# A change to a kernel

A Trainium2 kernel in raw Bass. Each change is traced through the code before it is run; then its result is given, and at the end why.

## The inputs

From the reference program:

~~~python
kernel_name = 'mk_decoder_preln_d4_seqx_r4_a9b01e'
~~~

The reference program's inputs, by name, type and shape:

~~~text
x: float32 [16, 112, 256]
ctx_768: float32 [16, 375, 192]
mask_BxS2_bf1: bool [16, 375]
L0_attn_mu_x: float32 [256]
L0_attn_W_x1: float32 [160, 256]
L0_attn_W_x2: float32 [256, 160]
L0_attn_x_bias: float32 [5, 256]
L0_attn_W_r: float32 [128, 256]
L0_attn_W_k: float32 [128, 256]
L0_attn_W_v: float32 [256, 256]
L0_attn_W_g: float32 [256, 256]
L0_attn_A_w: float32 [64, 256]
L0_attn_B_w: float32 [128, 64]
L0_attn_b_w: float32 [128]
L0_attn_bonus: float32 [4, 32]
L0_attn_gn_weight: float32 [256]
L0_attn_gn_bias: float32 [256]
L0_attn_W_o: float32 [256, 256]
L0_xattn_Wq: float32 [256, 256]
L0_xattn_bq: float32 [256]
L0_xattn_Wk: float32 [192, 256]
L0_xattn_bk: float32 [256]
L0_xattn_Wv: float32 [192, 256]
L0_xattn_bv: float32 [256]
L0_xattn_Wo: float32 [256, 256]
L0_xattn_bo: float32 [256]
L0_ffn_router_w: float32 [256, 8]
L0_ffn_w1: float32 [256, 1024]
L0_ffn_b1: float32 [1024]
L0_ffn_w2: float32 [1024, 256]
L0_ffn_b2: float32 [256]
L1_attn_pre_norm_w: float32 [256]
L1_attn_in_proj_w: float32 [768, 256]
L1_attn_short_w: float32 [768, 1, 3]
L1_attn_short_b: float32 [768]
L1_attn_log_poles: float32 [256, 16, 1]
L1_attn_residues: float32 [256, 16]
L1_attn_D_skip: float32 [256]
L1_attn_out_proj_w: float32 [256, 256]
L1_attn_post_norm_w: float32 [256]
L1_attn_l1_w: float32 [672, 256]
L1_attn_l2_w: float32 [672, 256]
L1_attn_l3_w: float32 [256, 672]
L1_xattn_Wq: float32 [256, 512]
L1_xattn_Wk: float32 [192, 512]
L1_xattn_Wv: float32 [192, 512]
L1_xattn_Wo: float32 [512, 256]
L1_xattn_bo: float32 [256]
L1_ffn_W1: float32 [8, 256, 1024]
L1_ffn_b1: float32 [8, 1024]
L1_ffn_W2: float32 [8, 512, 256]
L1_ffn_b2: float32 [8, 256]
L1_ffn_Wr: float32 [256, 8]
L1_ffn_br: float32 [8]
L2_attn_qkv_w: float32 [768, 256]
L2_attn_qkv_b: float32 [768]
L2_attn_kn_g: float32 [16]
L2_attn_kn_b: float32 [16]
L2_attn_vn_g: float32 [16]
L2_attn_vn_b: float32 [16]
L2_attn_temperature: float32 [16, 1, 1]
L2_attn_attn_bias: float32 [16, 16, 16]
L2_attn_p1_w: float32 [256, 256]
L2_attn_p1_b: float32 [256]
L2_attn_p2_w: float32 [256, 256]
L2_attn_p2_b: float32 [256]
L2_xattn_Wq: float32 [256, 256]
L2_xattn_Wk: float32 [192, 256]
L2_xattn_Wv: float32 [192, 256]
L2_xattn_Wo: float32 [256, 256]
L2_ffn_w_gate: float32 [8, 256]
L2_ffn_W1: float32 [8, 256, 1024]
L2_ffn_b1: float32 [8, 1024]
L2_ffn_W2: float32 [8, 1024, 256]
L2_ffn_b2: float32 [8, 256]
L3_attn_Wq: float32 [256, 256]
L3_attn_bq: float32 [256]
L3_attn_Wk: float32 [256, 256]
L3_attn_bk: float32 [256]
L3_attn_Wv: float32 [256, 256]
L3_attn_bv: float32 [256]
L3_attn_Wo: float32 [256, 256]
L3_attn_bo: float32 [256]
L3_attn_head_mask: float32 [16]
L3_xattn_Wq: float32 [256, 256]
L3_xattn_bq: float32 [256]
L3_xattn_Wk: float32 [256, 192]
L3_xattn_bk: float32 [256]
L3_xattn_Wv: float32 [256, 192]
L3_xattn_bv: float32 [256]
L3_ffn_w_gate: float32 [256, 16]
L3_ffn_w_noise: float32 [256, 16]
L3_ffn_W1: float32 [16, 256, 512]
L3_ffn_b1: float32 [16, 512]
L3_ffn_W2: float32 [16, 512, 256]
L3_ffn_b2: float32 [16, 256]
~~~

## The kernel

This version passes the check below. Parts that the changes do not touch are left out, as marked.

~~~python
from contextlib import ExitStack
import numpy as np
import concourse.bass as bass
from concourse import mybir
F32 = mybir.dt.float32
U8 = mybir.dt.uint8
ACT = mybir.ActivationFunctionType
ALU = mybir.AluOpType
AX = mybir.AxisListType
T, B, D = 112, 16, 256
N = T * B
S2, CD = 375, 192
# ... lines 13 to 23 left out
class Signal:
    def __init__(self, sem, base=HEAD):
        self.sem, self.base = sem, base
    def at(self, n):
        return self.sem, self.base + n
    def advance(self, n):
        self.base += n
class Chain:
    def __init__(self, eng, signal):
        self.eng, self.counter, self.n, self.start = eng, signal, 0, 0
    def link(self, ins):
        ins.then_inc(self.counter.sem, 1)
        self.n += 1
        self.eng.wait_ge(*self.counter.at(self.start + self.n))
# ... lines 38 to 41 left out
        self.per, self.done = per, self.start + self.n
# ... lines 43 to 47 left out
    def close(self):
        self.counter.advance(self.start + self.n)
class Core:
    def __init__(self, nc, ctx):
        self.nc, self.signals, self.tiles = nc, {}, 0
        self.X = ctx.enter_context(nc.sbuf_tensor("X", [T, B * D], F32))
        self.XT = ctx.enter_context(nc.sbuf_tensor("XT", [KP, 2, N], F32))
        self.ident = ctx.enter_context(nc.sbuf_tensor("ident", [KP, KP], F32))
        self.ps = ctx.enter_context(nc.psum_tensor("ps", [KP, 8, 512], F32))
        self.spark, self.sparks = ctx.enter_context(nc.sbuf_tensor("spark", [1, 64], F32)), 0
        for name in SIGNALS:
            self.signals[name] = Signal(ctx.enter_context(nc.semaphore(name)))
        for name in FROM_ZERO:
            self.signals[name] = Signal(ctx.enter_context(nc.semaphore(name)), 0)
    def tile(self, ctx, name, shape, dtype=F32):
        self.tiles += 1
        return ctx.enter_context(self.nc.sbuf_tensor(f"{name}_{self.tiles}", shape, dtype))
    def __getitem__(self, name):
        return self.signals[name]
    def advance(self, **events):
        for name, n in events.items():
            self.signals[name].advance(n)
# ... lines 70 to 72 left out
    def x(self, b):
        return self.X[:, bass.ds(b * D, D)]
SIGNALS = ["vec_step", "act_step", "pool_step",
           "pack_in", "const_in", "ctx_in0", "ctx_in1", "exp_in0", "exp_in1", "toep_in0", "toep_in1",
           "x_in", "x_out", "stats_done", "rstd_done", "norm_done", "norm_tr", "norm_ev",
# ... lines 78 to 85 stand in the diff
           "pv_mm", "ot_ev", "wo_mm", "res_done", "mask_done", "job_mm", "job_out", "ri_done",
# ... lines 87 to 93 stand in the diff
    def view(field, parts=None):
        off, p, cols = layout[field]
        return tile[0:(parts or p), off:off + cols]
# ... lines 97 to 99 left out
def layer_norm(k, pack=None, keep=None, rms_w=None, source=None, plain=True, ahead=None,
               meanwhile=None):
    nc = k.nc
    src = source if source is not None else k.X
    with ExitStack() as ctx:
        sb = lambda n, s: k.tile(ctx, n, s, F32)
# ... lines 106 to 111 left out
        xn = sb("ln_xn", [T, 4, D])
# ... lines 113 to 117 left out
        with nc.Block(no_gpsimd_drain=True) as block:
            @block.sync
            def _(sp):
                if pack is not None:
                    tile, dram, total = pack
                    h = total // 2
                    sp.dma_start(tile[:, 0:h], dram[:, 0:h]).then_inc(k["pack_in"].sem, 16)
                    sp.dma_start(tile[:, h:total], dram[:, h:total]).then_inc(k["pack_in"].sem, 16)
                    if ahead is not None:
                        ahead(sp)
                    sp.wait_ge(*k["pack_in"].at(32))
# ... lines 129 to 177 left out
            def _(g):
                for n in range(4 if two_pows else 2):
                    cols = slice(n % 2 * HB, (n % 2 + 1) * HB)
                    out = rstd if n < 2 else both
                    g.wait_ge(*stats.at(n + 1))
                    g.tensor_tensor(out[:, cols], tmp[:, cols], half[:, cols], ALU.pow).then_inc(rdone.sem, 1)
                if meanwhile is not None:
                    meanwhile(g)
            @block.tensor
            def _(pe):
                with pe.Fori(0, B // 4) as i:
                    for u in range(4):
                        pe.wait_ge(*ndone.at(4 * i + u + 1))
                        pe.wait_ge(*nev.at(4 * i + u - 3))
                        for c in range(2):
                            last = pe.transpose(k.ps[0:KP, u, c * T:(c + 1) * T], xn[:, u, c * KP:(c + 1) * KP],
                                                k.ident[0:T, 0:T])
                        last.then_inc(ntr.sem, 1)
# ... lines 196 to 212 left out
        k.advance(pack_in=32 if pack is not None else 0, stats_done=4 if two_pows else 2,
                  rstd_done=4 if two_pows else 2, norm_done=B, norm_tr=B, norm_ev=B)
def feed_forward(k, name, dram, layout, experts, rows, hidden, gated, act_fn, gates=None, src=None):
    nc = k.nc
    src = k.XT if src is None else src
    ring = min(hidden, 4)
# ... lines 219 to 221 left out
    pairs = max(experts // 2, 1)
# ... lines 223 to 326 left out
        k.advance(up_mm=n * hidden, up_act=n * hidden, up_used=n * hidden if gated else 0, down_mm=n,
                  down_added=n * GB, exp_in0=16 * ((experts + 1) // 2), exp_in1=16 * (experts // 2))
def router(k, E, w, bias, gates, mode):
    nc = k.nc
    with ExitStack() as ctx:
        sb = lambda n, s: k.tile(ctx, n, s, F32)
# ... lines 333 to 341 left out
        n_g = 1 if mode == "topk_sum" else E
        g3 = gates[:, :].rearrange("p (e b) -> p b e", b=B)
        with nc.Block(no_gpsimd_drain=True) as block:
# ... lines 345 to 375 left out
            def _(v):
# ... lines 377 to 404 left out
                else:
# ... lines 406 to 411 left out
                    else:
                        ch.link(v.tensor_tensor(ex[:, :, :], ex[:, :, :],
                                                inv[:, :].unsqueeze(2).broadcast_to([T, B, E]), ALU.mult))
# ... lines 415 to 457 stand in the diff
    gates = k.tile(ctx, name + "_gates", [T, spec["experts"] * B], F32)
    layer_norm(k, pack=(tile, dram, lay["_total"]))
    if spec["mode"] == "fixed":
        fixed_gates(k, gates, p("b2"))
    else:
        E = lay["router"][2] // 2
# ... lines 464 to 466 left out
    elay, edram = packs[name + "_experts"]
    feed_forward(k, name, edram, elay, spec["experts"], KP, spec["hidden"], spec["gated"], spec["act"], gates)
def fixed_gates(k, gates, b2):
    nc = k.nc
    logits = [0.0, 100.0, 0.0, 0.0]
    E = len(logits)
    with ExitStack() as ctx:
        sb = lambda n, s: k.tile(ctx, n, s, F32)
        ex = sb("fg_ex", [T, E])
        sm = sb("fg_sum", [T, 1])
        gT = sb("fg_gT", [E, T])
        br = sb("fg_b", [T, D])
        with nc.Block(no_gpsimd_drain=True) as block:
# ... lines 480 to 499 left out
            def _(act):
                act.wait_ge(*k["gate_v"].at(1))
                act.activation(ex[:, :], ex[:, :], ACT.Exp).then_inc(k["gate_a"].sem, 1)
                act.wait_ge(*k["gt_tr"].at(1))
                act.activation(gT[:, :], k.ps[0:E, 4, 0:T], ACT.Copy).then_inc(k["gt_ev"].sem, 1)
            @block.tensor
            def _(pe):
                pe.wait_ge(*k["gate_v"].at(2))
                pe.transpose(k.ps[0:E, 4, 0:T], ex[:, :], k.ident[0:T, 0:T]).then_inc(k["gt_tr"].sem, 1)
                pe.wait_ge(*k["gt_ev"].at(1))
                pe.matmul(k.ps[0:T, 6, 0:D], gT[:, :], b2, start=True, stop=True).then_inc(k["gb_mm"].sem, 1)
        k.advance(gate_v=2, gate_a=1, gt_tr=1, gt_ev=1, gb_mm=1)
# ... lines 512 to 517 left out
KT = 128
PICKS = 2
def token_tiles(E):
    return (PICKS * N + E * (KT - 1)) // KT
# ... lines 522 to 531 stand in the diff
    with ExitStack() as ctx:
        sb = lambda n, sh: k.tile(ctx, n, sh, F32)
        earlier, ones = sb("earlier", [T, T]), sb("ones", [T, T])
        chosen, slot, hit = sb("chosen", [T, E, B]), sb("slot_f", [T, E, B]), sb("hit", [T, E, B])
        total, sums = sb("total", [T, E, B]), sb("sums", [T, 2, E, B])
# ... lines 537 to 548 stand in the diff
                g.wait_ge(*s["rg_const"].at(1))
                g.affine_select(out=earlier[:, :], in_=ones[:, :], compare_op=ALU.is_gt, fill=0.0, base=0,
                                pattern=[[1, T]], channel_multiplier=-1).then_inc(s["rg_const"].sem, 1)
            @block.tensor
            def _(pe):
                pe.wait_ge(*s["rg_const"].at(2))
                pe.wait_ge(*s["rg_chosen"].at(1))
                pe.matmul(k.ps[0:T, 0, 0:E * B], earlier[:, :], flat(chosen), start=True, stop=True)
                pe.matmul(k.ps[0:T, 1, 0:E * B], ones[:, :], flat(chosen), start=True, stop=True).then_inc(
                    s["rg_counted"].sem, 1)
            @block.vector
            def _(v):
                ch = Chain(v, s["vec_step"])
                v.tensor_scalar(flat(chosen), gates[:, :], 0.0, None, ALU.is_gt).then_inc(s["rg_chosen"].sem, 1)
                v.wait_ge(*s["rg_chosen"].at(1))
# ... lines 564 to 593 left out
                ch.link(v.tensor_scalar(pick[:, 0, :], pick[:, 0, :], none, None, ALU.add))
                ch.link(v.scalar_tensor_tensor(hit[:, :, :], slot[:, :, :], 1.0, chosen[:, :, :], ALU.add,
                                               ALU.mult))
# ... lines 597 to 603 stand in the diff
                    ch.link(v.tensor_tensor(hit[:, :, :], hit[:, :, :], g3, ALU.mult))
# ... lines 605 to 629 stand in the diff
    first_cols = 2 * wide
    assert layout["w1"] == (0, KP, first_cols) and wide == 1024 and NT % 2 == 1
    rest = total - first_cols
    o2, ob = (layout[f][0] - first_cols for f in ("w2", "b1"))
    with ExitStack() as ctx:
        sb = lambda n, sh: k.tile(ctx, name + "_" + n, sh, F32)
        xs, xT = sb("xs", [KT, 2, D]), sb("xsT", [KP, 2, 2, KT])
# ... lines 637 to 642 left out
        x_in, y_out = [s["rg_in0"], s["rg_in1"]], [s["rg_out0"], s["rg_out1"]]
        def expert(eng, t):
            return nc.values_load(route.expert[0:1, bass.ds(t, 1)], engines=[eng], min_val=0,
# ... lines 646 to 689 stand in the diff
                    pe.wait_ge(*x_in[u].at(8 * (t - u) + 16))
                    pe.wait_ge(*s["rg_xT"].at(t - 1))
                    for c in range(2):
                        last = pe.transpose(k.ps[:, 4 + u, c * KT:(c + 1) * KT], xs[:, u, c * KP:(c + 1) * KP],
                                            k.ident[:, :])
                    last.then_inc(s["rg_turned"].sem, 1)
                def first_product(t, u):
                    pe.wait_ge(*s["rg_xT"].at(t + 1))
                    pe.wait_ge(*w_in[u].at(8 * (t - u) + 16))
                    pe.wait_ge(*s["rg_hT"].at(t - 1))
# ... lines 700 to 705 left out
                        last.then_inc(s["rg_up"].sem, 1)
# ... lines 707 to 714 left out
                    last.then_inc(s["rg_down"].sem, 1)
# ... lines 716 to 726 left out
            def _(act):
# ... lines 728 to 731 left out
                        s["rg_xT"].sem, 1)
                def step(t, u):
# ... lines 734 to 736 left out
                    if gated:
                        act.wait_ge(*s["rg_hT"].at(t))
                    else:
                        act.wait_ge(*s["rg_down"].at(t - 1))
                    for m in range(hidden):
                        if m == 4:
                            act.wait_ge(*s["rg_up"].at(2 * t + 2))
# ... lines 744 to 746 left out
                    last.then_inc(s["rg_first" if gated else "rg_hT"].sem, 1)
                copy_tokens(0, 0)
                in_turn(act, step)
            @block.vector
# ... lines 751 to 757 stand in the diff
                        copy_y(t - 1, 1 - u)
                    if gated:
                        e = expert(mybir.EngineType.DVE, t)
                        v.wait_ge(*s["rg_first"].at(t + 1))
                        v.wait_ge(*s["rg_up"].at(2 * t + 2))
                        v.wait_ge(*s["rg_down"].at(t - 1))
                        for m in range(hidden):
                            last = v.scalar_tensor_tensor(hT[:, u, m, :], k.ps[:, 2 * u + 1, m * KT:(m + 1) * KT],
                                                          weights[:, bass.ds(e * rest + (ob + 4 + m), 1)],
                                                          first[:, m, :], ALU.add, ALU.mult)
# ... lines 768 to 803 stand in the diff
    tile, p = pack_tile(k, ctx, name + "_pack", lay)
    elay, edram = packs[name + "_experts"]
    elay = dict(elay, _experts=E)
    first_cols, total = elay["w1"][2], elay["_total"]
    rest = total - first_cols
    weights = k.tile(ctx, name + "_weights", [KP, E * rest])
    gates = k.tile(ctx, name + "_gates", [T, E * B])
    xn = k.tile(ctx, name + "_xn", [T, B * D])
    route = Routing(k, ctx, E)
    def load_experts(sp):
        for e in range(E):
# ... lines 815 to 831 stand in the diff
    tile, p = pack_tile(k, ctx, name + "_pack", lay)
    pack = {f: p(f) for f in lay if f != "_total"}
    C = H * dh // KP
# ... lines 835 to 838 left out
    E = R // dh
# ... lines 840 to 842 left out
    TURNS = B // 2
# ... lines 844 to 847 left out
    sb = lambda n, sh, d=F32: k.tile(ctx, name + "_" + n, sh, d)
    src = sb("src", [KP, 2, 2, S2])
    KT = sb("kT", [KP, 2, C, S2])
# ... lines 851 to 871 left out
                         .broadcast_to([T, B * S2])).then_inc(s["x_in"].sem, 16)
    def constants(g):
        ch = Chain(g, s["pool_step"])
# ... lines 875 to 885 left out
    k.advance(pool_step=constants.links)
    if W == 4:
        places = {(0, "a"): ("K", 0), (0, "b"): ("K", 1), (1, "a"): ("O", 0), (1, "b"): ("Q", 0),
                  (2, "b"): ("V", 0), (3, "a"): ("V", 1), (3, "b"): ("V", 2)}
    else:
        places = {(0, "a"): ("K", 0), (0, "b"): ("K", 1), (1, "a"): ("K", 2), (1, "b"): ("K", 3),
                  (2, "a"): ("O", 0), (2, "b"): ("Q", 0), (3, "a"): ("V", 0), (3, "b"): ("V", 1),
                  (3, "c"): ("V", 2)}
# ... lines 894 to 910 left out
        if (p, at) not in places:
# ... lines 912 to 938 left out
        def _(sp):
            for b in (2, 3):
                sp.wait_ge(*job_mm.at(prepared(b - 2, J_V)))
                load_context(sp, b, b % 2)
            with sp.Fori(2, TURNS) as i:
                for u in range(2):
                    sp.wait_ge(*job_mm.at(prepared(i * 2 + u - 2, J_V)))
                    load_context(sp, i * 2 + u, u)
# ... lines 947 to 1190 left out
    k.advance(sc_mm=units, sc_read=units if clamp else 0, max_done=units * HALVES, exp_done=units, ri_done=units,
              prob_done=units, pt_mm=units * KN, pt_ev_a=units * KN, pv_mm=units // E, ot_ev=B, job_mm=B * JN, job_out=B * JN,
              x_in=16 if mask else 0, mask_done=B if mask else 0, ctx_in0=TURNS * 16, ctx_in1=TURNS * 16,
              pool_step=1 if "bo" in pack else 0)
def self_attention(k, ctx, name, packs):
    nc, s = k.nc, k.signals
    lay, dram = packs[name]
    tile, p = pack_tile(k, ctx, name + "_pack", lay)
    wq, wk, wv, wo = (chunks(p(n), 2) for n in ("wq", "wk", "wv", "wo"))
    sb = lambda n, sh: k.tile(ctx, name + "_" + n, sh, F32)
    UH, U, TURNS = 8, 4, B // 2
    TURN, OUT = 2, 3
    xs = sb("xs", [KP, 2, 2, T])
    KT = sb("kT", [KP, 2, 2, T])
# ... lines 1205 to 1213 left out
        ch = Chain(g, s["pool_step"])
# ... lines 1215 to 1221 left out
    k.advance(pool_step=3)
# ... lines 1223 to 1394 left out
    k.advance(sc_mm=units, max_done=units, exp_done=units, ri_done=units, prob_done=units, pt_mm=2 * units,
              pt_ev_a=2 * units, pv_mm=B, ot_ev=B, job_mm=3 * B, job_out=3 * B, xs_copied=B, pool_step=1)
# ... lines 1397 to 1429 left out
def sub_l3_xattn(k, ctx, name, packs):
    nc = k.nc
    lay, dram = packs[name]
# ... lines 1433 to 1436 left out
    sb = lambda n, sh: k.tile(ctx, name + "_" + n, sh, F32)
# ... lines 1438 to 1443 left out
    k.advance(pool_step=1)
    qT = sb("qT", [KP, 2, 2, T])
    KT = sb("kT", [KP, 2, 2, S2])
# ... lines 1447 to 1451 left out
    TURNS = B // 2
    with nc.Block(no_gpsimd_drain=True) as block:
        @block.sync
        def _(sp):
            with sp.Fori(0, TURNS) as i:
                for u in range(2):
                    sp.wait_ge(*s["v_mm"].at((i * 2 + u - 1) * KN))
                    sp.dma_start(src[0:CR, u, :, :], k.aps["in_ctx"][bass.ds(i * 2 + u, 1), :, :, :]
                                 .rearrange("b p c n -> (b p) c n")).then_inc(ctx_in[u].sem, 16)
# ... lines 1461 to 1565 left out
    k.advance(lin_mm=B, qm_done=B, kt_mm=2 * B, kt_ev=2 * B, v_mm=B * KN, v_ev=B * KN, sc_mm=B, max_done=B,
              exp_done=B, pt_mm=B, pt_ev_a=B, pv_mm=B, res_done=B, ctx_in0=TURNS * 16, ctx_in1=TURNS * 16)
# ... lines 1568 to 1581 left out
        sb = lambda n, sh: k.tile(ctx, "po_" + n, sh, F32)
# ... lines 1583 to 1640 left out
        k.advance(norm_done=B, norm_tr=B, norm_ev=B, wo_mm=B, res_done=B)
def sub_l0_attn(k, ctx, name, packs):
    nc = k.nc
    lay, dram = packs[name]
# ... lines 1645 to 1647 left out
    outer = lambda n, sh: k.tile(ctx, name + "_" + n, sh, F32)
    V = outer("V", [T, B * D])
    GV = outer("G", [T, B * D])
    R, K, E = (outer(n, [KP, N]) for n in ("R", "K", "E"))
    with ExitStack() as mid:
        sb = lambda n, sh: k.tile(mid, name + "_" + n, sh, F32)
# ... lines 1654 to 1815 left out
                def store(n, dst, rows, cols, fn, **kw):
                    act.wait_ge(*prod.at(n + 1))
                    act.activation(dst, k.ps[rows, bank(n), 0:cols], fn, **kw).then_inc(done.sem, 1)
# ... lines 1819 to 1838 left out
        k.advance(p_a=10 * G, p_b=10 * G, p_c=first_job(G), p_d=first_job(G), p_e=2, p_f=2, p_g=2 * G - 2)
    O = V
    rwkv_matrix(k, name, p, R, K, E, V, O)
    with ExitStack() as mid:
        sb = lambda n, sh: k.tile(mid, name + "_" + n, sh, F32)
# ... lines 1844 to 1869 left out
            def _(act):
                act.wait_ge(*s["p_a"].at(1))
                act.activation(sq[:, :], O[:, :], ACT.Square).then_inc(s["p_b"].sem, 1)
                act.activation(GV[:, :], GV[:, :], ACT.Silu).then_inc(s["p_b"].sem, 1)
            @block.gpsimd
            def _(g):
                g.wait_ge(*s["p_a"].at(2))
                g.tensor_tensor(rstd[:, :], var[:, :], half[:, :], ALU.pow).then_inc(s["p_c"].sem, 1)
        k.advance(p_a=2, p_b=2, p_c=1)
# ... lines 1879 to 1884 left out
        sb = lambda n, sh: k.tile(ctx, name + "_" + n, sh, F32)
# ... lines 1886 to 2084 left out
                def store(g, b):
                    n = g * GB + b
                    act.wait_ge(*outs.at(n + 1))
                    act.activation(O[:, n * D:(n + 1) * D], k.ps[0:T, 6 + b % 2, 0:D], ACT.Copy).then_inc(copied.sem, 1)
# ... lines 2089 to 2169 left out
        k.advance(rw_zero=3, rw_rb=1, **{"rw_" + n: G for n in ("sums", "exps", "q", "masked", "k", "kk", "p", "diag",
                                                                "diag_ev", "tr", "ad")},
                  **{"rw_" + n: B for n in ("tm", "lev", "taken", "whole", "out", "copied")})
# ... lines 2173 to 2178 left out
    for rows in (64, 96):
# ... lines 2180 to 2201 left out
        def _(pe):
            with pe.Fori(0, G) as g:
                for c in range(C):
                    pe.wait_ge(*s["lin_act"].at(g * C + c - C + 1))
                    for kc in range(2):
                        last = pe.matmul(k.ps[:, c, 0:GT], w[:, kc, c * KP:(c + 1) * KP],
                                         k.XT[:, kc, bass.ds(g * GT, GT)], start=(kc == 0), stop=(kc == 1))
                    last.then_inc(s["lin_mm"].sem, 1)
        if meanwhile is not None:
            @block.vector
            def _(v):
                meanwhile(v)
        @block.scalar
        def _(act):
            k.table(act, fn)
            with act.Fori(0, G) as g:
                for c in range(C):
                    act.wait_ge(*s["lin_mm"].at(g * C + c + 1))
                    act.activation(dst[:, c, bass.ds(g * GT, GT)], k.ps[:, c, 0:GT], fn,
                                   bias=bias[:, c:c + 1] if bias is not None else 0.0).then_inc(
                                       s["lin_act"].sem, 1)
    k.advance(lin_mm=G * C, lin_act=G * C)
def backwards(ap):
    step, n = ap.ap[-1]
    return bass.AP(tensor=ap.tensor, offset=ap.offset + (n - 1) * step, ap=[*ap.ap[:-1], [-step, n]])
TQ = 64
# ... lines 2228 to 2230 left out
    lay, dram = packs[name]
    tile, p = pack_tile(k, ctx, name + "_pack", lay)
    outer = lambda n, sh: k.tile(ctx, name + "_" + n, sh, F32)
# ... lines 2234 to 2238 left out
        sb = lambda n, sh: k.tile(mid, name + "_" + n, sh, F32)
# ... lines 2240 to 2248 left out
            ib = lambda n, sh: k.tile(inner, name + "_" + n, sh, F32)
# ... lines 2250 to 2260 left out
                def _(sp):
                    sp.wait_ge(*rows_ready.at(2))
                    sp.dma_start(rows_dram[T:2 * T - 1, :], zero[0:T - 1, :]).then_inc(rows_out.sem, 16)
                    sp.dma_start(rows_dram[0:T, :], hT[:, :]).then_inc(rows_out.sem, 16)
                    sp.wait_ge(*rows_out.at(32))
                    load_toeplitz(sp, 0)
                    load_toeplitz(sp, 1)
# ... lines 2268 to 2368 left out
            ib = lambda n, sh: k.tile(inner, name + "_" + n, sh, F32)
# ... lines 2370 to 2375 left out
                def _(sp):
                    for q in range(2, NQ):
                        sp.wait_ge(*prod.at((q - 1) * per))
                        load_toeplitz(sp, q)
# ... lines 2380 to 2418 left out
                    v.memset(xq[:, :, :, :], 0.0).then_inc(s["vec_step"].sem, 1)
# ... lines 2420 to 2441 left out
    k.advance(pool_step=1)
# ... lines 2443 to 2457 left out
    lay, dram = packs[name]
    tile, p = pack_tile(k, ctx, name + "_pack", lay)
    sb = lambda n, sh: k.tile(ctx, name + "_" + n, sh, F32)
# ... lines 2461 to 2465 left out
    xs = sb("xs", [KP, 2, 2, T])
# ... lines 2467 to 2476 left out
        ch = Chain(v, s["vec_step"])
# ... lines 2478 to 2579 left out
    k.advance(pool_step=3 * B, p_a=B, p_b=B, p_c=B, p_d=B, p_e=B, p_f=B, p_g=B, p_h=B, p_i=B, p_j=B, p_k=B, p_l=B)
    lay2, dram2 = packs[name + "_mlp"]
    feed_forward(k, name + "_mlp", dram2, lay2, 1, KP, 2, False, ACT.Gelu, src=AT)
def on_diagonal(blocks, rows=16):
    out = np.zeros((KP, 2, KP), np.float32)
    for h in range(16):
        c, at = h // 8, (h % 8) * rows
# ... lines 2587 to 2598 left out
def build_program(nc, aps, layouts, layers):
    with ExitStack() as ctx:
# ... lines 2601 to 2603 left out
        with nc.Block(no_gpsimd_drain=True) as block:
            names = list(SIGNALS)
            @block.gpsimd
            def _(g):
                g.memset(k.spark[:, :], 0.0)
            def raise_all(eng, part):
                for name in names[part::4]:
                    eng.sem_inc(k[name].sem, HEAD)
            @block.vector
            def _(v):
                raise_all(v, 0)
            @block.scalar
            def _(act):
                raise_all(act, 1)
            @block.tensor
            def _(pe):
                raise_all(pe, 2)
# ... lines 2621 to 2629 stand in the diff
            def _(v):
                v.memset(routed_zeros[:, :], 0.0).then_inc(k["vec_step"].sem, 1)
                v.wait_ge(*k["vec_step"].at(1))
# ... lines 2633 to 2641 stand in the diff
                             aps["in_x"].rearrange("b t d -> t b d")).then_inc(k["x_in"].sem, 16)
                sp.wait_ge(*k["x_in"].at(16))
            @block.gpsimd
            def _(g):
                g.memset(k.ident[:, :], 0.0).then_inc(k["pool_step"].sem, 1)
                g.wait_ge(*k["pool_step"].at(1))
                g.affine_select(out=k.ident[:, :], in_=k.ident[:, :], compare_op=ALU.not_equal, fill=1.0, base=0,
                                pattern=[[-1, KP]], channel_multiplier=1).then_inc(k["pool_step"].sem, 1)
                g.wait_ge(*k["pool_step"].at(2))
        k.advance(pool_step=2, x_in=16, vec_step=1)
# ... lines 2652 to 2661 left out
        with nc.Block(no_gpsimd_drain=True) as block:
            @block.sync
            def _(sp):
# ... lines 2665 to 2671 stand in the diff
    return v.reshape(-1, rows).T
def on_rows(v, parts=KP):
    return np.broadcast_to(v.reshape(1, -1), (parts, v.size))
# ... lines 2675 to 2683 left out
def host_ffn(name, a):
    w = {key[len(name) + 1:]: v for key, v in a.items() if key.startswith(name + "_")}
    if name == "L0_ffn":
        small = dict(router=by_rows(w["router_w"]), b2=w["b2"][None])
        experts = [dict(w1=by_rows(w["w1"]), w2=by_rows(w["w2"]), b1=columns(w["b1"]))]
    elif name == "L1_ffn":
        small = dict(router=by_rows(w["Wr"]), router_b=w["br"][:, None], b2=w["b2"])
        experts = [dict(w1=by_rows(w["W1"][e]), w2=by_rows(w["W2"][e]), b1=columns(w["b1"][e])) for e in range(8)]
    elif name == "L2_ffn":
        small = dict(router=by_rows(w["w_gate"].T), b2=w["b2"])
        experts = [dict(w1=by_rows(w["W1"][e]), w2=by_rows(w["W2"][e]), b1=columns(w["b1"][e])) for e in range(8)]
    else:
        small = dict(b2=w["b2"][:4])
# ... lines 2697 to 2702 stand in the diff
def lay_out(inputs, layers):
    a = {n: np.asarray(v) for n, v in inputs.items()}
# ... lines 2705 to 2732 left out
~~~

## The check

Each version is built for the chip and then run in the instruction-level simulator with its race detector on. The run must end, and the outputs must be finite and agree with the reference within bounds. A version can fail by a data race, a semaphore race, a deadlock, NaN or inf, wrong values, a read of memory that it has not written, or a refusal by the build. The simulator fills memory that was never written with NaN and refuses most reads of bytes that still belong to an earlier tile. The race detector takes semaphore waits and drains, with what follows from them, as order. Queue order serves between TensorE's matmuls and transposes, except in the row-tile case below; on another engine it does not order a compute instruction's write after an earlier compute instruction's read, whatever the distance. It also counts as data races, when nothing orders them, two engines on one PSUM bank and 32-partition quadrant, reads included; two matmuls from different row tiles of one tiling mode into one bank and quadrant; and two Pool instructions in which different Q7 cores both read or both write the same 16 partitions, the cores being counted from each operand's start partition. A wait on an engine's compute instruction covers its earlier compute instructions. Most reads of SBUF or PSUM bytes last written under another tensor's name are refused, padding included.

## Change 1, to the kernel above

~~~diff
--- before.py
+++ after.py
@@ -78,8 +78,8 @@
            "up_mm", "up_act", "up_used", "down_mm", "down_added",
            "lin_mm", "lin_act", "lin_vec",
            "rt_mm", "rt_ev", "rt_tr", "rt_lg", "gate_v", "gate_a", "gs_copied", "gt_tr", "gt_ev", "gb_mm", "gb_added",
-           "rows_zeroed", "rg_const", "rg_chosen", "rg_counted", "rg_placed", "rg_in0", "rg_in1", "rg_out0",
-           "rg_out1", "rg_turned", "rg_xT", "rg_up", "rg_w0", "rg_w1", "rg_first", "rg_hT", "rg_down", "rg_y",
+           "rows_zeroed", "rg_const", "rg_chosen", "rg_counted", "rg_hot", "rg_listed", "rg_put",
+           "rg_turned", "rg_xT", "rg_up", "rg_w0", "rg_w1", "rg_first", "rg_hT", "rg_down", "rg_y", "rg_got0", "rg_got1",
            "rg_added",
            "v_padded", "ones_row", "kt_mm", "kt_ev", "v_mm", "v_ev", "qm_done", "ctx_used", "xs_copied",
            "sc_mm", "sc_read", "max_done", "exp_done", "prob_done", "pt_mm", "pt_ev_a",
@@ -87,7 +87,7 @@
            "rw_sums", "rw_exps", "rw_q", "rw_masked", "rw_k", "rw_kk", "rw_p", "rw_diag", "rw_diag_ev", "rw_tr",
            "rw_ad", "rw_tm", "rw_lev", "rw_taken", "rw_whole", "rw_out", "rw_copied", "rw_zero", "rw_rb",
            "p_a", "p_b", "p_c", "p_d", "p_e", "p_f", "p_g", "p_h", "p_i", "p_j", "p_k", "p_l"]
-FROM_ZERO = ["rg_put", "rg_got0", "rg_got1", "rg_got2", "rg_got3"]
+FROM_ZERO = ["rg_in0", "rg_in1", "rg_out0", "rg_out1"]
 def pack_tile(k, ctx, name, layout):
     total = layout["_total"]
     tile = k.tile(ctx, name, [KP, total], F32)
@@ -415,43 +415,108 @@
                         ch.link(v.tensor_reduce(gates[:, :], ex[:, :, :], AX.X, ALU.add))
                 ch.close()
         k.advance(rt_mm=G, rt_ev=G, rt_tr=G, rt_lg=G, gate_v=1, gate_a=1)
-def add_second_biases(k, gates, n_g, b2, meanwhile=None):
+def add_second_biases(k, gates, n_g, b2, route=None, consts=None):
     g3 = gates[:, :].rearrange("p (e b) -> p b e", b=B)
+    s = k.signals
     with ExitStack() as ctx:
         gs = k.tile(ctx, "gates_in_order", [T, B, n_g], F32)
         gT = k.tile(ctx, "gates_turned", [n_g, B, T], F32)
+        if route is not None:
+            picks, part = PICKS * B, PICKS * B // 4
+            most = route.tiles + 2
+            sb = lambda n, sh: k.tile(ctx, n, sh, F32)
+            past, rest, place = sb("past", [T, picks, most]), sb("rest", [T, picks]), sb("place", [T, picks, KT])
+            owned = sb("owned", [T, picks, 2, most - 1])
+            chosen = route.pick[:, :, :].rearrange("p n b -> p (n b)")
+            spare = k.tile(ctx, "spare", [KT, most - 1], F32)
+            marks, ranks, ids, spares = consts
+            along = lambda ap, n: ap.unsqueeze(2).broadcast_to([T, ap.shape[1], n])
         with k.nc.Block(no_gpsimd_drain=True) as block:
-            if meanwhile is not None:
-                block.gpsimd(meanwhile)
             @block.tensor
             def _(pe):
-                pe.wait_ge(*k["gs_copied"].at(1))
+                def biases(i):
+                    b = 2 * i
+                    pe.wait_ge(*s["gt_ev"].at(b // 4 + 1))
+                    pe.wait_ge(*s["gb_added"].at(i - 1))
+                    for j in range(2):
+                        last = pe.matmul(k.ps[0:T, 4 + i % 2, j * D:(j + 1) * D], gT[:, b + j, :], b2, start=True,
+                                         stop=True)
+                    last.then_inc(s["gb_mm"].sem, 1)
+                def list_rows(c):
+                    pe.wait_ge(*s["rg_hot"].at(c + 1))
+                    for n in range(c * part, (c + 1) * part):
+                        last = pe.matmul(k.ps[0:KT, 6, 0:2 * (most - 1)], place[:, n, :],
+                                         owned[:, n, :, :].rearrange("p w q -> p (w q)"), start=(n == 0),
+                                         stop=(n == picks - 1))
+                    last.then_inc(s["rg_listed"].sem, 1)
+                pe.wait_ge(*s["gs_copied"].at(1))
                 for q in range(B // 4):
                     for j in range(4):
                         last = pe.transpose(k.ps[0:n_g, q, j * T:(j + 1) * T], gs[:, 4 * q + j, :],
                                             k.ident[0:T, 0:T])
-                    last.then_inc(k["gt_tr"].sem, 1)
-                for b in range(0, B, 2):
-                    pe.wait_ge(*k["gt_ev"].at(b // 4 + 1))
-                    pe.wait_ge(*k["gb_added"].at(b // 2 - 1))
-                    for j in range(2):
-                        last = pe.matmul(k.ps[0:T, 4 + b // 2 % 2, j * D:(j + 1) * D], gT[:, b + j, :], b2,
-                                         start=True, stop=True)
-                    last.then_inc(k["gb_mm"].sem, 1)
+                    last.then_inc(s["gt_tr"].sem, 1)
+                for i in range(4):
+                    biases(i)
+                for c in range(4):
+                    if route is not None:
+                        list_rows(c)
+                    if c < 2:
+                        biases(4 + 2 * c)
+                        biases(5 + 2 * c)
             @block.scalar
             def _(act):
                 for q in range(B // 4):
-                    act.wait_ge(*k["gt_tr"].at(q + 1))
+                    act.wait_ge(*s["gt_tr"].at(q + 1))
                     act.activation(gT[:, 4 * q:4 * q + 4, :], chunks(k.ps[0:n_g, q, 0:4 * T], 4),
-                                   ACT.Copy).then_inc(k["gt_ev"].sem, 1)
+                                   ACT.Copy).then_inc(s["gt_ev"].sem, 1)
             @block.vector
             def _(v):
-                v.tensor_copy(gs[:, :, :], g3).then_inc(k["gs_copied"].sem, 1)
-                for b in range(0, B, 2):
-                    v.wait_ge(*k["gb_mm"].at(b // 2 + 1))
-                    v.tensor_tensor(k.X[:, b * D:(b + 2) * D], k.ps[0:T, 4 + b // 2 % 2, 0:2 * D],
-                                    k.X[:, b * D:(b + 2) * D], ALU.add).then_inc(k["gb_added"].sem, 1)
-        k.advance(gs_copied=1, gt_tr=B // 4, gt_ev=B // 4, gb_mm=B // 2, gb_added=B // 2)
+                ch = Chain(v, s["vec_step"])
+                def add(i):
+                    b = 2 * i
+                    v.wait_ge(*s["gb_mm"].at(i + 1))
+                    v.tensor_tensor(k.X[:, b * D:(b + 2) * D], k.ps[0:T, 4 + i % 2, 0:2 * D],
+                                    k.X[:, b * D:(b + 2) * D], ALU.add).then_inc(s["gb_added"].sem, 1)
+                def own_tiles():
+                    ch.link(v.tensor_tensor(past[:, :, :], along(chosen, most),
+                                            marks.unsqueeze(1).broadcast_to([T, picks, most]), ALU.is_ge))
+                    ch.link(v.tensor_reduce(rest[:, :], past[:, :, :], AX.X, ALU.add))
+                    ch.link(v.tensor_scalar(rest[:, :], rest[:, :], -float(KT), float(KT), ALU.mult, ALU.add))
+                    ch.link(v.tensor_tensor(rest[:, :], rest[:, :], chosen, ALU.add))
+                    ch.link(v.tensor_tensor(past[:, :, 0:most - 1], past[:, :, 0:most - 1], past[:, :, 1:most],
+                                            ALU.subtract))
+                def own_rows():
+                    for w in range(2):
+                        last = v.tensor_tensor(owned[:, :, w, :], past[:, :, 0:most - 1],
+                                               along(ids[:, w * picks:(w + 1) * picks], most - 1), ALU.mult)
+                    ch.link(last)
+                def places(c):
+                    at = slice(c * part, (c + 1) * part)
+                    v.tensor_tensor(place[:, at, :], along(rest[:, at], KT),
+                                    ranks.unsqueeze(1).broadcast_to([T, part, KT]), ALU.is_equal).then_inc(
+                                        s["rg_hot"].sem, 1)
+                v.tensor_copy(gs[:, :, :], g3).then_inc(s["gs_copied"].sem, 1)
+                if route is None:
+                    for i in range(B // 2):
+                        add(i)
+                else:
+                    own_tiles()
+                    add(0)
+                    add(1)
+                    own_rows()
+                    for c in range(4):
+                        places(c)
+                        if c < 3:
+                            add(2 + 2 * c)
+                            add(3 + 2 * c)
+                    v.wait_ge(*s["rg_listed"].at(4))
+                    listed = k.ps[0:KT, 6, 0:2 * (most - 1)].rearrange("p (w q) -> p w q", w=2)
+                    ch.link(v.scalar_tensor_tensor(spare[:, :], listed[:, 1, :], 0.0, spares, ALU.is_equal, ALU.mult))
+                    v.tensor_copy(route.rows[:, 0, :], listed[:, 0, :])
+                    v.tensor_tensor(route.rows[:, 1, :], listed[:, 1, :], spare[:, :], ALU.add)
+                ch.close()
+        k.advance(gs_copied=1, gt_tr=B // 4, gt_ev=B // 4, gb_mm=B // 2, gb_added=B // 2,
+                  rg_hot=4 if route is not None else 0, rg_listed=4 if route is not None else 0)
 def sub_ffn(k, ctx, name, packs, spec):
     lay, dram = packs[name]
     tile, p = pack_tile(k, ctx, name + "_pack", lay)
@@ -522,10 +587,11 @@
 class Routing:
     def __init__(self, k, ctx, E):
         self.tiles = token_tiles(E)
-        self.slot = k.tile(ctx, "slot", [T, PICKS, B], mybir.dt.int32)
+        self.pick = k.tile(ctx, "pick", [T, PICKS, B], F32)
+        self.rows = k.tile(ctx, "rows", [KT, 2, self.tiles + 1], mybir.dt.int32)
         self.weight = k.tile(ctx, "weight", [T, PICKS, B], F32)
         self.expert = k.tile(ctx, "expert", [1, self.tiles + 2], mybir.dt.int32)
-def place_tokens(k, route, gates, E, steps, turns):
+def place_tokens(k, route, xn, gates, E, steps, turns):
     nc, s = k.nc, k.signals
     most = N // KT
     none = float((route.tiles + 1) * KT)
@@ -537,12 +603,17 @@
         over, used = sb("over", [T, E, most]), sb("used", [T, E])
         ends, start = sb("ends", [T, 2, E]), sb("start", [T, E])
         passed, owner = sb("passed", [1, route.tiles + 2, E]), sb("owner", [1, route.tiles + 2])
-        pick = sb("pick", [T, PICKS, B])
+        pick = route.pick
         two = sb("two", [T, B])
         flat = lambda ap: ap[:, :, :].rearrange("p e b -> p (e b)")
         by_token = lambda ap: ap[:, :, :].rearrange("p e b -> p b e")
         g3 = gates[:, :].rearrange("p (e b) -> p e b", e=E)
         with nc.Block(no_gpsimd_drain=True) as block:
+            @block.sync
+            def _(sp):
+                sp.wait_ge(*s["rows_zeroed"].at(32))
+                sp.dma_start(k.rows_x[1:1 + N, :].rearrange("(b t) d -> t b d", t=T),
+                             xn[:, :].rearrange("t (b d) -> t b d", b=B)).then_inc(s["rg_put"].sem, 16)
             @block.gpsimd
             def _(g):
                 g.memset(ones[:, :], 1.0).then_inc(s["rg_const"].sem, 1)
@@ -597,7 +668,6 @@
                 ch.link(v.tensor_reduce(pick[:, 1, :], by_token(hit), AX.X, ALU.max))
                 ch.link(v.tensor_scalar(pick[:, 1, :], pick[:, 1, :], 1.0, None, ALU.subtract))
                 ch.link(v.tensor_tensor(pick[:, 1, :], pick[:, 1, :], pick[:, 0, :], ALU.max))
-                v.tensor_copy(route.slot[:, :, :], pick[:, :, :]).then_inc(s["rg_placed"].sem, 1)
                 for n in range(PICKS):
                     ch.link(v.tensor_tensor(hit[:, :, :], slot[:, :, :],
                                             pick[:, n:n + 1, :].broadcast_to([T, E, B]), ALU.is_equal))
@@ -605,25 +675,16 @@
                     ch.link(v.tensor_reduce(route.weight[:, n, :], by_token(hit), AX.X, ALU.add))
                 ch.link(v.tensor_tensor(two[:, :], pick[:, 1, :], pick[:, 0, :], ALU.is_gt))
                 v.tensor_tensor(route.weight[:, 1, :], route.weight[:, 1, :], two[:, :], ALU.mult)
+                ch.link(v.tensor_scalar(two[:, :], two[:, :], -none, none, ALU.mult, ALU.add))
+                ch.link(v.tensor_tensor(pick[:, 1, :], pick[:, 1, :], two[:, :], ALU.add))
                 ch.link(v.tensor_tensor(passed[:, :, :], turns[:, :, :],
                                         ends[0:1, ea:ea + 1, :].broadcast_to([1, route.tiles + 2, E]), ALU.is_ge))
                 ch.link(v.tensor_reduce(owner[:, :], passed[:, :, :], AX.X, ALU.add))
                 ch.link(v.tensor_scalar(owner[:, :], owner[:, :], float(E - 1), None, ALU.min))
                 v.tensor_copy(route.expert[:, :], owner[:, :])
                 ch.close()
-        k.advance(rg_const=2, rg_chosen=1, rg_counted=1, rg_placed=1)
-def scatter_tokens(k, route, xn, rows):
-    s = k.signals
-    def scatter(g):
-        g.wait_ge(*s["rows_zeroed"].at(16))
-        for b in range(B):
-            for n in range(PICKS):
-                g.indirect_dma_start(rows[:, :],
-                                     bass.IndirectOffsetOnAxis(ap=route.slot[:, n, b:b + 1], axis=0),
-                                     xn[:, b * D:(b + 1) * D], None).then_inc(s["rg_put"].sem, 16)
-        g.wait_ge(*s["rg_put"].at(16 * PICKS * B))
-    return scatter
-def expert_tiles(k, route, name, weights, dram, layout, rows_in, rows_out, hidden, gated, act_fn):
+        k.advance(rg_const=2, rg_chosen=1, rg_counted=1)
+def expert_tiles(k, route, name, weights, dram, layout, hidden, gated, act_fn):
     nc, s = k.nc, k.signals
     NT, total = route.tiles, layout["_total"]
     wide = (2 if gated else 1) * hidden * KP
@@ -646,44 +707,53 @@
                                   max_val=layout["_experts"] - 1,
                                   skip_runtime_bounds_check_because="place_tokens clamps it to the experts")
         def in_turn(eng, step):
-            step(0, 0)
-            with eng.Fori(0, NT // 2) as i:
+            for t in range(3):
+                step(t, t % 2)
+            with eng.Fori(1, NT // 2) as i:
                 for u in range(2):
                     step(2 * i + u + 1, 1 - u)
         with nc.Block(no_gpsimd_drain=True) as block:
             @block.sync
             def _(sp):
-                def load(t, u):
-                    sp.dma_start(xs[:, u, :], rows_in[bass.ds(t * KT, KT), :]).then_inc(x_in[u].sem, 16)
                 def load_first(t, u):
                     e = expert(mybir.EngineType.SP, t)
                     sp.wait_ge(*s["rg_up"].at(2 * t - 2))
                     sp.dma_start(w1[:, u, :, :].rearrange("p c n -> p (c n)"),
                                  dram[bass.ds(e, 1), :, 0:first_cols].rearrange("e p n -> (e p) n")).then_inc(
                                      w_in[u].sem, 16)
-                def store(t, u):
-                    sp.wait_ge(*s["rg_y"].at(t + 1))
-                    sp.dma_start(rows_out[bass.ds(t * KT, KT), :], y[:, u, :]).then_inc(y_out[u].sem, 16)
                 for t in range(2):
-                    load(t, t)
                     load_first(t, t)
-                sp.wait_ge(*s["rg_turned"].at(1))
-                load(2, 0)
                 load_first(2, 0)
                 with sp.Fori(0, NT // 2) as i:
                     for u in range(2):
-                        t = 2 * i + u + 1
-                        sp.wait_ge(*s["rg_turned"].at(t + 1))
-                        load(t + 2, 1 - u)
-                        load_first(t + 2, 1 - u)
-                        store(t - 1, u)
-                store(NT - 1, 0)
-                sp.wait_ge(*x_in[0].at(16 * ((NT + 3) // 2)))
-                sp.wait_ge(*x_in[1].at(16 * ((NT + 2) // 2)))
+                        load_first(2 * i + u + 3, 1 - u)
                 sp.wait_ge(*w_in[0].at(16 * ((NT + 3) // 2)))
                 sp.wait_ge(*w_in[1].at(16 * ((NT + 2) // 2)))
-                sp.wait_ge(*y_out[0].at(16 * ((NT + 1) // 2)))
-                sp.wait_ge(*y_out[1].at(16 * (NT // 2)))
+            @block.gpsimd
+            def _(g):
+                def fetch(t):
+                    g.wait_ge(*s["rg_turned"].at(t - 1))
+                    g.indirect_dma_start(xs[:, t % 2, :], None, k.rows_x[:, :],
+                                         bass.IndirectOffsetOnAxis(ap=route.rows[:, 0, t:t + 1], axis=0)).then_inc(
+                                             x_in[t % 2].sem, 16)
+                def send(t):
+                    g.wait_ge(*s["rg_y"].at(t + 1))
+                    g.indirect_dma_start(k.rows_y[:, :],
+                                         bass.IndirectOffsetOnAxis(ap=route.rows[:, 1, t:t + 1], axis=0),
+                                         y[:, t % 2, :], None).then_inc(y_out[t % 2].sem, 16)
+                g.wait_ge(*s["rg_put"].at(16))
+                fetch(0)
+                fetch(1)
+                for t in range(NT):
+                    if t + 2 <= NT:
+                        fetch(t + 2)
+                    if t > 0:
+                        send(t - 1)
+                send(NT - 1)
+                g.wait_ge(*x_in[0].at(16 * ((NT + 2) // 2)))
+                g.wait_ge(*x_in[1].at(16 * ((NT + 1) // 2)))
+                g.wait_ge(*y_out[0].at(16 * ((NT + 1) // 2)))
+                g.wait_ge(*y_out[1].at(16 * (NT // 2)))
             @block.tensor
             def _(pe):
                 def turn_tokens(t, u):
@@ -751,7 +821,8 @@
             def _(v):
                 def copy_y(t, u):
                     v.wait_ge(*s["rg_down"].at(t + 1))
-                    v.wait_ge(*y_out[u].at(8 * (t - u)))
+                    if not (isinstance(t, int) and t < 2):
+                        v.wait_ge(*y_out[u].at(8 * (t - u)))
                     v.tensor_copy(y[:, u, :], k.ps[:, 6 + u, 0:D]).then_inc(s["rg_y"].sem, 1)
                 def step(t, u):
                     if not (isinstance(t, int) and t == 0):
@@ -768,36 +839,43 @@
                         last.then_inc(s["rg_hT"].sem, 1)
                 in_turn(v, step)
                 copy_y(NT - 1, 0)
-        k.advance(rg_in0=16 * ((NT + 3) // 2), rg_in1=16 * ((NT + 2) // 2), rg_out0=16 * ((NT + 1) // 2),
+        k.advance(rg_put=16, rg_in0=16 * ((NT + 2) // 2), rg_in1=16 * ((NT + 1) // 2), rg_out0=16 * ((NT + 1) // 2),
                   rg_out1=16 * (NT // 2), rg_turned=NT + 1, rg_xT=NT + 1, rg_up=2 * NT, rg_w0=16 * ((NT + 3) // 2),
                   rg_w1=16 * ((NT + 2) // 2), rg_hT=NT, rg_first=NT if gated else 0, rg_down=NT, rg_y=NT)
-def gather_results(k, route, name, rows):
+def gather_results(k, route, name):
     s = k.signals
-    ring = 4
+    parts = 8
+    per = B // parts
     with ExitStack() as ctx:
-        got = k.tile(ctx, name + "_got", [T, ring, PICKS * D], F32)
-        into = [s[f"rg_got{r}"] for r in range(ring)]
+        got = k.tile(ctx, name + "_got", [T, B, PICKS, D], F32)
+        into = [s[f"rg_got{r}"] for r in range(2)]
         with k.nc.Block(no_gpsimd_drain=True) as block:
-            @block.gpsimd
-            def _(g):
-                for b in range(B):
-                    if b >= ring:
-                        g.wait_ge(*s["rg_added"].at(b - ring + 1))
-                    for n in range(PICKS):
-                        g.indirect_dma_start(got[:, b % ring, n * D:(n + 1) * D], None, rows[:, :],
-                                             bass.IndirectOffsetOnAxis(ap=route.slot[:, n, b:b + 1], axis=0)
-                                             ).then_inc(into[b % ring].sem, 16)
+            def load(eng, r):
+                rows = k.rows_y[1:1 + PICKS * N, :].rearrange("(b n t) d -> t b n d", n=PICKS, t=T)
+                for q in range(r, parts, 2):
+                    if q >= 4:
+                        eng.wait_ge(*into[r].at(16 * (q // 2 - 1)))
+                    eng.dma_start(got[:, q * per:(q + 1) * per, :, :], rows[:, q * per:(q + 1) * per, :, :]).then_inc(
+                        into[r].sem, 16)
+                eng.wait_ge(*into[r].at(16 * (parts // 2)))
+            @block.sync
+            def _(sp):
+                load(sp, 0)
+            @block.scalar
+            def _(act):
+                load(act, 1)
             @block.vector
             def _(v):
                 ch = Chain(v, s["vec_step"])
                 for b in range(B):
-                    v.wait_ge(*into[b % ring].at(16 * PICKS * (b // ring + 1)))
-                    ch.link(v.scalar_tensor_tensor(k.x(b), got[:, b % ring, 0:D], route.weight[:, 0, b:b + 1],
-                                                   k.x(b), ALU.mult, ALU.add))
-                    v.scalar_tensor_tensor(k.x(b), got[:, b % ring, D:2 * D], route.weight[:, 1, b:b + 1],
-                                           k.x(b), ALU.mult, ALU.add).then_inc(s["rg_added"].sem, 1)
+                    q = b // per
+                    v.wait_ge(*into[q % 2].at(16 * (q // 2 + 1)))
+                    ch.link(v.scalar_tensor_tensor(k.x(b), got[:, b, 0, :], route.weight[:, 0, b:b + 1], k.x(b),
+                                                   ALU.mult, ALU.add))
+                    v.scalar_tensor_tensor(k.x(b), got[:, b, 1, :], route.weight[:, 1, b:b + 1], k.x(b), ALU.mult,
+                                           ALU.add).then_inc(s["rg_added"].sem, 1)
                 ch.close()
-        k.advance(rg_added=B, **{f"rg_got{r}": 16 * PICKS * (B // ring) for r in range(ring)})
+        k.advance(rg_added=B, **{f"rg_got{r}": 16 * (parts // 2) for r in range(2)})
 def sub_routed_ffn(k, ctx, name, packs, spec):
     E = spec["experts"]
     lay, dram = packs[name]
@@ -815,17 +893,16 @@
             sp.dma_start(weights[:, e * rest:(e + 1) * rest], edram[e, :, first_cols:total]).then_inc(k["exp_in0"].sem, 16)
     layer_norm(k, pack=(tile, dram, lay["_total"]), keep=xn, ahead=load_experts)
     router(k, E, chunks(p("router"), 2), p("router_b") if "router_b" in lay else None, gates, spec["mode"])
-    place_tokens(k, route, gates, E, p("steps").rearrange("p (e j) -> p e j", e=E),
+    place_tokens(k, route, xn, gates, E, p("steps").rearrange("p (e j) -> p e j", e=E),
                  p("turns").rearrange("p (t e) -> p t e", e=E))
-    add_second_biases(k, gates, E, p("b2"), meanwhile=scatter_tokens(k, route, xn, k.rows_in))
-    k.advance(rg_put=16 * PICKS * B)
+    add_second_biases(k, gates, E, p("b2"), route, (p("marks")[0:T, :], p("ranks")[0:T, :], p("ids"), p("spares")))
     with k.nc.Block(no_gpsimd_drain=True) as block:
         @block.tensor
         def _(pe):
             pe.wait_ge(*k["exp_in0"].at(16 * E))
     k.advance(exp_in0=16 * E)
-    expert_tiles(k, route, name, weights, edram, elay, k.rows_in, k.rows_out, spec["hidden"], spec["gated"], spec["act"])
-    gather_results(k, route, name, k.rows_out)
+    expert_tiles(k, route, name, weights, edram, elay, spec["hidden"], spec["gated"], spec["act"])
+    gather_results(k, route, name)
 def context_attention(k, ctx, name, packs, H, dh, mask=False, clamp=False):
     nc = k.nc
     lay, dram = packs[name]
@@ -2621,9 +2698,9 @@
             @block.sync
             def _(sp):
                 raise_all(sp, 3)
-        tiles = token_tiles(8) + 2
-        k.rows_in = nc.dram_tensor("rows_in", [tiles * KT, D], F32).ap()
-        k.rows_out = nc.dram_tensor("rows_out", [(tiles - 2) * KT, D], F32).ap()
+        blank = PICKS * N // KT + 1
+        k.rows_x = nc.dram_tensor("rows_x", [1 + N, D], F32).ap()
+        k.rows_y = nc.dram_tensor("rows_y", [1 + PICKS * N + (token_tiles(8) + 1) * KT, D], F32).ap()
         routed_zeros = k.tile(ctx, "zeros", [KT, D])
         with nc.Block(no_gpsimd_drain=True) as block:
             @block.vector
@@ -2633,9 +2710,10 @@
             @block.scalar
             def _(act):
                 act.wait_ge(*k["vec_step"].at(1))
-                act.dma_start(k.rows_in.rearrange("(n p) d -> p n d", p=KT),
-                              routed_zeros[:, :].unsqueeze(1).broadcast_to([KT, tiles, D])).then_inc(
+                act.dma_start(k.rows_y[0:blank * KT, :].rearrange("(n p) d -> p n d", p=KT),
+                              routed_zeros[:, :].unsqueeze(1).broadcast_to([KT, blank, D])).then_inc(
                                   k["rows_zeroed"].sem, 16)
+                act.dma_start(k.rows_x[0:1, :], routed_zeros[0:1, :]).then_inc(k["rows_zeroed"].sem, 16)
             @block.sync
             def _(sp):
                 sp.dma_start(k.X[:, :].rearrange("t (b d) -> t b d", b=B),
@@ -2665,7 +2743,7 @@
                 sp.dma_start(aps["out"].rearrange("b t d -> t b d"),
                              k.X[:, :].rearrange("t (b d) -> t b d", b=B)).then_inc(k["x_out"].sem, 16)
                 sp.wait_ge(*k["x_out"].at(16))
-                sp.wait_ge(*k["rows_zeroed"].at(16))
+                sp.wait_ge(*k["rows_zeroed"].at(32))
 def by_rows(w, rows=KP):
     return w.reshape(-1, rows, w.shape[1]).transpose(1, 0, 2).reshape(rows, -1)
 def columns(v, rows=KP):
@@ -2697,6 +2775,14 @@
         experts = [dict(w1=by_rows(w["W1"][e]), w2=by_rows(w["W2"][e]), b1=columns(w["b1"][e])) for e in range(4)]
     if FFN[name]["experts"] == 8:
         small["steps"] = on_rows(np.tile(np.arange(N // KT, dtype=np.float32) * KT, 8))
+        at = np.arange(T, dtype=np.float32)[:, None]
+        pairs = np.arange(PICKS * B, dtype=np.float32)[None]
+        pick, batch = pairs // B, pairs % B
+        small["ids"] = np.concatenate([1 + batch * T + at, 1 + (batch * PICKS + pick) * T + at], axis=1)
+        small["marks"] = on_rows(np.arange(token_tiles(8) + 2, dtype=np.float32) * KT)
+        small["spares"] = (1 + PICKS * N + np.arange(token_tiles(8) + 1, dtype=np.float32)[None] * KT
+                           + np.arange(KT, dtype=np.float32)[:, None])
+        small["ranks"] = on_rows(np.arange(KT, dtype=np.float32))
         small["turns"] = on_rows(np.repeat(np.arange(token_tiles(8) + 2, dtype=np.float32), 8), 1)
     done = [packed(e) for e in experts]
     return {name: packed(small), name + "_experts": (np.stack([d[0] for d in done]), done[0][1])}
~~~

### Trace

1. Hunks in order.
- Signals: `rg_placed` goes, `rg_hot`, `rg_listed`, `rg_put`, `rg_got0/1` enter `SIGNALS`; `rg_in0/1`, `rg_out0/1` move to `FROM_ZERO`.
- `add_second_biases`: new `past`, `rest`, `place`, `owned`, `spare`; PSUM banks 0-3, 4, 5 and new bank 6.
- `Routing`: `slot` becomes `pick` and `rows`.
- `place_tokens`: an SP store of `xn` to `rows_x`; the `slot` copy goes; two new links on `two` and `pick[:, 1]`.
- `scatter_tokens` goes.
- `expert_tiles`: three static steps; Pool indirect `fetch` and `send`.
- `gather_results`: `got` holds all batches, eight plain DMAs on two queues.
- `build_program`: `rows_x`, `rows_y`, two zero DMAs. `host_ffn`: `ids`, `marks`, `spares`, `ranks`.

2. Signals. `rows_zeroed` now gets two DMAs, and its printed waits ask for 32, the sum, so neither can be passed early. `rg_in0` starts at 0: fetches 0, 2, ..., 34 are 18, and `16 * ((35 + 2) // 2)` = 288 = 18·16. `rg_in1` gets t = 1..35 odd, 18, and `16 * (36 // 2)` = 288. `fetch` runs for `t + 2 <= NT`, so up to t = 35, and 36 columns of `rows` exist. The counts agree.

3. Numbers. `token_tiles(8)` = (3584 + 1016) // 128 = 35. `most` = 37 and `none` = 36·128 = 4608. For a slot of 300, `past` has three ones, `rest` = 300 - 384 + 128 = 44, and the difference of neighbours leaves one at q = 2. That is row 44 of tile 2, as wanted. For an absent second pick, `pick[:, 1]` = pick0 + 4608, all 37 marks pass and the differences are all zero, so nothing is owned.

4. Does the in-place subtraction spoil its input? Element i reads i and i + 1 and writes i, ascending, in fp32 `tensor_tensor`, which the Trainium skill (VectorE: DVE Perf Modes) gives only the 1x mode for fp32. Element i + 1 is read before it is rewritten.

5. Can PE and DVE in `add_second_biases` block each other? PE: biases 0..3, list 0, biases 4, 5, list 1, biases 6, 7, lists 2, 3. DVE: own_tiles, add 0, add 1, own_rows, places 0, add 2, 3, places 1, add 4, 5, places 2, add 6, 7, places 3. Biases 2 and 3 want adds 1 and 2 in count, available before `own_rows`. Biases 4 wants count 3, from add(2) after places(0); its predecessor list 0 wants only places(0). Biases 6 and 7 want counts 5 and 6, from adds 4 and 5. No cycle. Bank 6 collects 32 matmuls from n == 0 to n == 31 with 72 columns; the bias groups stay in banks 4 and 5, so their `start=True` clears other zero regions. DVE reads bank 6 after `rg_listed` at 4.

6. `places(c)` reads `rest`, which `own_tiles` linked, and `ranks`. `own_rows` links its second write, whose wait covers the first. The two writes lie in different `w`. Nothing later writes `past`, `rest` or `owned`. The `spare` product is linked before its use. These accesses are ordered.

7. `place_tokens`, the new links, taken one instruction at a time:
`ch.link(v.tensor_tensor(two[:, :], pick[:, 1, :], pick[:, 0, :], ALU.is_gt))` writes `two` and DVE waits for it.
`v.tensor_tensor(route.weight[:, 1, :], route.weight[:, 1, :], two[:, :], ALU.mult)` reads `two`; no increment, no wait follows.
`ch.link(v.tensor_scalar(two[:, :], two[:, :], -none, none, ALU.mult, ALU.add))` writes `two`.
Does anything order that write after the read by the weight product? The chain's last wait stands before the product and covers only the `is_gt`. The wait that `ch.link` adds comes after the `tensor_scalar` is issued. The check states that on an engine other than TensorE queue order does not order a write after an earlier read, whatever the distance. The pair is unordered over the same 16 floats on 112 partitions. In the old version the next instruction wrote `passed`, so the unlinked product was harmless. By that statement this is a data race, present on every run of a routed layer.

8. DRAM rows. `rows_x` is 1793 rows: row 0 zeroed, 1..1792 stored by SP. `rows_y` has 1 + 3584 + 4608 = 8193 rows; the largest spare index is 1 + 3584 + 35·128 + 127 = 8192. The zeroed part is 29·128 = 3712 rows, covering the gathered 3584. Real targets and spares are all different, so no scatter repeats an index. Bounds hold.

9. `expert_tiles`: static steps 0, 1, 2, then `Fori(1, 17)` gives 3..34. `copy_y` skips its wait for t < 2, where `y_out` would be asked for 0; for t = 2 it asks for 16, the first send on slot 0. `fetch(2)` waits for `rg_turned` at 1, so slot 0 has been turned. `send(t - 1)` follows `fetch(t + 2)`, which needs turn t + 1; that turn's own waits are for fetched rows and `rg_xT` at t, not y, so no cycle shows among the printed lines.

10. `gather_results`: SP issues q = 0 and q = 2 on `rg_got0` with no wait between (`if q >= 4`). DVE waits for `into[0].at(16)` for q = 0. The Trainium skill (DMA: Bandwidth & Descriptors) says that two DMAs in flight on one semaphore can fill each other's count, so that 16 does not prove q = 0 landed. The same goes for the q = 4 wait. This is a second suspicion, of the semaphore kind, and lies later in the program than step 7.

11. Space: the new tiles in the bias block are 4736 + 128 + 16384 + 9216 + 144 bytes, about 30 KiB, and `got` grows from 8 to 32 KiB; the total cannot be formed from the printed lines, and no printed sum points near the limit.

12. Weighing. The arithmetic, bounds, counts and PE/DVE order close. Two faults stay open: the overwrite of `two` after an unguarded read in `place_tokens`, met first and on every schedule, and the shared count in `gather_results`, met later. The forecast is a data race on `two`.

Verdict before the run: it fails with a data race (chance of passing: 12 in 100).

### Result

The version failed with a semaphore race.

~~~text
SemaphoreRace: SP (I-11685) waits for semaphore $153 rg_got0 >= 80, which can be met by SP (I-11682) (incremented it to 80) and also by SP (I-11683) (incremented it to 96): on hardware the wait may pass after either.
~~~

## Trying a fix

Step 10 found this: SP's wait for `rg_got0` >= 80, likely before q = 4, can be met by I-11682 or I-11683, likely q = 0 and q = 2. One transfer per semaphore must be in flight; `rg_got1` is alike. Step 7's unlinked read of `two` also needs its wait.

~~~diff
--- before.py
+++ after.py
@@ -675,5 +675,5 @@
                     ch.link(v.tensor_reduce(route.weight[:, n, :], by_token(hit), AX.X, ALU.add))
                 ch.link(v.tensor_tensor(two[:, :], pick[:, 1, :], pick[:, 0, :], ALU.is_gt))
-                v.tensor_tensor(route.weight[:, 1, :], route.weight[:, 1, :], two[:, :], ALU.mult)
+                ch.link(v.tensor_tensor(route.weight[:, 1, :], route.weight[:, 1, :], two[:, :], ALU.mult))
                 ch.link(v.tensor_scalar(two[:, :], two[:, :], -none, none, ALU.mult, ALU.add))
                 ch.link(v.tensor_tensor(pick[:, 1, :], pick[:, 1, :], two[:, :], ALU.add))
@@ -854,6 +854,6 @@
                 rows = k.rows_y[1:1 + PICKS * N, :].rearrange("(b n t) d -> t b n d", n=PICKS, t=T)
                 for q in range(r, parts, 2):
-                    if q >= 4:
-                        eng.wait_ge(*into[r].at(16 * (q // 2 - 1)))
+                    if q >= 2:
+                        eng.wait_ge(*into[r].at(16 * (q // 2)))
                     eng.dma_start(got[:, q * per:(q + 1) * per, :, :], rows[:, q * per:(q + 1) * per, :, :]).then_inc(
                         into[r].sem, 16)
~~~

Each queue now waits for 16, 32 and 48 before its second, third and fourth load, so every later increment follows those that the SP, ACT and DVE waits count. The linked product is waited for before `two` is rewritten, and `Chain` counts the extra link itself. No total or space changes. The remaining risk is a further fault in the new bias block or the indirect transfers, which the first message may have hidden. Chance of passing: 85 in 100.

The patched version passed the check.

The run confirms the patch as a whole; no chip ran it. The value of `HEAD` stands in left-out lines, so which of SP's waits has the value 80 is not printed; the shared count does not depend on it. Serial loads cure the shared count, but q = 0 and q = 2 no longer overlap on a queue. "No total or space changes" is false for one total: the link raises the `vec_step` count. "One transfer per semaphore must be in flight" is too broad: a wait that counts both allows two. That step 7's read "also needs its wait" is unproven.

## Why change 1 failed

For a wait for at least a count, an uncounted increment is safe when ordered after the wait or after the counted increments. Before, the vector wait counted both gathers of a batch, and a slot's next gathers waited for `rg_added`. A chip would be exposed too (not run): the vector wait for q = 0 could pass on a mixed 16 and read `got` before it has landed. The page reports such stale reads on trn2.

The trace in hindsight. Step 10 had the real cause, including the q = 4 wait, but step 12 ranked it below step 7. Step 7 called the unlinked read of `two`, followed by `ch.link(v.tensor_scalar(two[:, :], two[:, :], -none, none, ALU.mult, ALU.add))`, a certain data race. The stated check wording supports that, but the message named a semaphore, so the forecast of step 12 was wrong about the failure. The patched version links that read together with the cure of step 10, so its pass does not bear out the certainty of step 7.

Step 9 also slips by one: `fetch(t + 2)` waits for `rg_turned` at t + 1, so for tile t to be turned, and that turn waits for `rg_xT` at t - 1; its conclusion stands.

For the chip, the skill's VectorE page says that a next operation that is not held starts before the pipe empties, and the stale data it reports is for reads after writes. No chip ran this write after a read.

Step 10 needed only the printed values: increments of 16 and 16 in flight against a wait for 16. The byte counts of step 11 recount correctly.

To carry over. When a change puts several DMAs in flight on one semaphore, list for each intermediate wait which unfinished DMAs can add to it. If one that the wait does not count can, and its increment is ordered neither after the wait nor after the increments that the wait counts, the wait does not prove which data has landed.
